# A change to a kernel

A Trainium2 kernel in raw Bass. Each change is traced through the code before it is run; then its result is given, and at the end why.

## The inputs

From the reference program:

~~~python
kernel_name = 'mk_macaron_d1_jaxref_r8_5de910'
_drawn_inputs = setup_inputs
def setup_inputs(seed: int=0):
    np.random.seed(seed)
    _w = jnp.asarray
    def _L0_attn_setup():
        import jax, jax.numpy as jnp
        import numpy as np
        BATCH, SEQ, D_MODEL, STATE_DIM = (8, 256, 128, 128)
        def _cayley_circulant_eigenvalues(a_params, n):
            half_n = n // 2
            a_full = jnp.zeros((n,), dtype=a_params.dtype)
            a_full = a_full.at[1:half_n].set(a_params[:half_n - 1])
            a_full = a_full.at[half_n + 1:].set(-a_params[:half_n - 1][::-1])
            omega = jnp.fft.fft(a_full).imag
            w2 = omega * omega
            denom = 1.0 + w2
            return ((1.0 - w2) / denom + 1j * (-2.0 * omega / denom)).astype(jnp.complex64)
        key = jax.random.key(seed)
        k1, k2, k3, k4 = jax.random.split(key, 4)
        u = jax.random.normal(k1, (BATCH, SEQ, D_MODEL), dtype=jnp.float32)
        a_params = jax.random.normal(k2, (STATE_DIM // 2,), dtype=jnp.float32) * 0.1
        B_w = jax.random.normal(k3, (STATE_DIM, D_MODEL), dtype=jnp.float32) / np.sqrt(D_MODEL).astype(np.float32)
        C_w = jax.random.normal(k4, (D_MODEL, STATE_DIM), dtype=jnp.float32) / np.sqrt(STATE_DIM).astype(np.float32)
        D = jnp.zeros((D_MODEL,), dtype=jnp.float32)
        return {'u': u, 'a_params': a_params, 'B_w': B_w, 'C_w': C_w, 'D': D}
    _L0_attn_in = _L0_attn_setup()
    def _L0_ffn_setup():
        import jax, jax.numpy as jnp
        import numpy as np
        B, S, D = (4, 256, 128)
        E = 8
        F = 512
        T = B * S
        CAP = 160
        key = jax.random.key(seed)
        k1, k2, k3, k4 = jax.random.split(key, 4)
        inputs = jax.random.normal(k1, (B, S, D), dtype=jnp.float32)
        gate_w = jax.random.normal(k2, (D, E), dtype=jnp.float32) / np.sqrt(D)
        w1 = jax.random.normal(k3, (E, D, F), dtype=jnp.float32) / np.sqrt(D)
        w2 = jax.random.normal(k4, (E, F, D), dtype=jnp.float32) / np.sqrt(F)
        return {'inputs': inputs, 'gate_w': gate_w, 'w1': w1, 'w2': w2}
    _L0_ffn_in = _L0_ffn_setup()
    _d = {'L0_attn_u': _L0_attn_in['u'], 'L0_attn_a_params': _L0_attn_in['a_params'], 'L0_attn_B_w': _L0_attn_in['B_w'], 'L0_attn_C_w': _L0_attn_in['C_w'], 'L0_attn_D': _L0_attn_in['D'], 'L0_ffn_gate_w': _L0_ffn_in['gate_w'], 'L0_ffn_w1': _L0_ffn_in['w1'], 'L0_ffn_w2': _L0_ffn_in['w2']}
    _x0 = _d['L0_attn_u']
    _d['L0_attn_u'] = jax.random.normal(jax.random.fold_in(jax.random.key(seed), 1), (8, 512, 128), dtype=_x0.dtype)
    del _x0
    return _d
def setup_inputs(seed=0):
    import zlib
    import numpy as np
    out = dict(_drawn_inputs(seed))
    spreads = {'L0_attn_D': (0.0, 0.8)}
    factors = {}
    for name, (base, spread) in spreads.items():
        noise = np.random.default_rng([zlib.crc32(name.encode()), seed]).standard_normal(out[name].shape)
        drawn = base * np.exp(spread * noise) if base else spread * noise
        out[name] = jnp.asarray(drawn.astype(out[name].dtype))
    for name, factor in factors.items():
        out[name] = (out[name] * factor).astype(out[name].dtype)
    return out
~~~

## The kernel

This version passes the check below. Parts that the changes do not touch are left out, as marked.

~~~python
import concourse.bass as bass
from concourse import mybir
from contextlib import ExitStack
def macaron_moe_ssm_kernel(nc, x_in, x_turned, a_params, b_w, c_w, c_w_turned, d_skip, gate_w, w1, w2,
                           const_center, const_first, const_early, const_late, out):
    F32, F16, BF16, I16, I32, U32 = (mybir.dt.float32, mybir.dt.float16, mybir.dt.bfloat16, mybir.dt.int16,
                                     mybir.dt.int32, mybir.dt.uint32)
    ALU, ACT, AX = mybir.AluOpType, mybir.ActivationFunctionType, mybir.AxisListType.X
    NB, SEQ, D = x_in.shape
    E, _, F = w1.shape
    P = 128
    T = NB * SEQ
    TB = SEQ // P
    NG = SEQ // TB
    PITCH = D + E
    NT = T // P
    CAP = 160
    SLOTS = E * CAP
    NS = SLOTS // P
    FC = F // P
    HC = FC // 2
    Q = 32
    SW = 64
    NSTRIP = SLOTS // SW
    PIECES = [[(0, NB)], [(0, 3), (3, 6), (6, NB)]]
    TURNED = [(0, 4), (4, NB)]
    HALF = NT // 2
    HS = NS // 2
    ROUTE_FROM = PIECES[1][0][1]
    RANKS = [2, 6]
    AHEAD = 4
    ROW_BANK = [3, 3, 3, 3, 2, 3, 2, 3, 2, 3]
    W1_BANK = [0, 1, 0, 1, 0, 1, 3, 3]
    SKIP = 2.0 * T
    EPS = 1e-5
    ctx = ExitStack()
    with ctx:
        def sb(name, shape, dt=F32):
            return ctx.enter_context(nc.sbuf_tensor(name, shape, dt))
        def sem(name):
            return ctx.enter_context(nc.semaphore(name))
        pair = [ctx.enter_context(nc.psum_tensor(f"pair{i}", [P, 1024], F32)) for i in range(4)]
# ... lines 43 to 48 left out
        def part(n):
            at[0] += n
            return ce[:, at[0] - n:at[0]]
# ... lines 52 to 66 left out
        eps = sb("eps", [P, 1])
# ... lines 68 to 106 left out
        xcT = sb("xcT", [P, SLOTS])
        gstat = sb("gstat", [P, NS, 6])
        gmv = sb("gmv", [P, NS, 2])
        gsd = sb("gsd", [P, NS])
        table_load = sb("table_load", [P, 2])
        grs = sb("grs", [P, NS])
        lg = sb("lg", [P, NS, E])
        lgx = sb("lgx", [P, NS])
        pe_ = sb("prob_e", [P, NS, E])
        psm = sb("prob_sum", [P, NS])
        prc = sb("prob_rc", [P, NS])
        gscale = sb("gscale", [P, NS])
        hT = sb("hT", [P, 2, FC, CAP])
        eoT = sb("eoT", [P, SLOTS])
        xnew = sb("xnew", [P, NS, D])
        om = sb("om", [P, 4])
        c1 = sb("c1", [P, TB + 1])
        s1 = sb("s1", [P, TB + 1])
        ct = sb("ct", [P, NG + 1])
        st = sb("st", [P, NG + 1])
        tmp = sb("tmp", [P, 2, NG // 2])
        xj = sb("xj", [P, TB, D])
        xj_part = sb("xj_part", [P, TB, D])
        vt = sb("vt", [P, TB, P])
        gg = sb("gg", [P, 2, PITCH])
        gt_part = sb("gt_part", [P, TB, PITCH])
        gt = sb("gt", [P, TB, PITCH])
# ... lines 134 to 136 left out
        lgs = sb("lgs", [P, NT, E])
        lgu = sb("lgu", [P, NT, E])
        lgy = sb("lgy", [P, NT, E])
        sstat = sb("sstat", [P, 2, TB, 6])
        smv = sb("smv", [P, NB, TB, 2])
        ssd = sb("ssd", [P, NB, TB])
        srs = sb("srs", [P, NB, TB])
        snb = sb("snb", [P, NB, TB])
        u = sb("u", [P, 3, TB, D])
# ... lines 146 to 152 left out
        x1_dram = nc.dram_tensor("x1_scratch", [T, D], F32, kind="Internal").ap()
        x_rows = x_in.rearrange("b s d -> (b s) d")
        out_rows = out.rearrange("b s d -> (b s) d")
        def tiles(rows, b):
            return rows[b * SEQ:(b + 1) * SEQ, :].rearrange("(p c) d -> p c d", c=TB)
        warm_set, eps_set, place_set, d_center = sem("warm_set"), sem("eps_set"), sem("place_set"), sem("d_center")
        d_first, d_early, d_late, d_gate, d_par, d_bw, d_cw, d_cwT, d_dsk = (
            sem(f"d_{n}") for n in ("first", "early", "late", "gate", "par", "bw", "cw", "cwT", "dsk"))
        d_w1 = [sem(f"d_w1_{i}") for i in range(E // 2)]
        d_w2 = [sem(f"d_w2_{i}") for i in range(2)]
        d_xt = [sem(f"d_xt{q}") for q in range(NB // 2)]
        d_x1 = [sem(f"d_x1_{b}") for b in range(NB)]
        d_fill = sem("d_fill")
        d_gather = [sem(f"d_gather{j}") for j in range(NS)]
        d_scatter = sem("d_scatter")
        d_out = sem("d_out")
        pool_set, pool_chain, dve_chain, rev_set = sem("pool_set"), sem("pool_chain"), sem("dve_chain"), sem("rev_set")
        gate_ps, gate_sb, omega_ps = sem("gate_ps"), sem("gate_sb"), sem("omega_ps")
        cg_ps, cg_sb, bh_ps, x0_sb, gh_ps, gg_sb = (sem(n) for n in ("cg_ps", "cg_sb", "bh_ps", "x0_sb", "gh_ps",
                                                                      "gg_sb"))
        xj_r, vt_ps, vt_sb, k_ps, k_sb, k0_sb, gate_parts, out_table = (
            sem(n) for n in ("xj_r", "vt_ps", "vt_sb", "k_ps", "k_sb", "k0_sb", "gate_parts", "out_table"))
        logits, act_chain = sem("logits"), sem("act_chain")
        lgT_ps, lgT_sb = sem("lgT_ps"), sem("lgT_sb")
        def piece(n, k):
            return n * len(PIECES[0]) + k
        def hot_parts(n, k):
            t0, t1 = (b * TB for b in PIECES[n][k])
            return [(t0, (t0 + t1) // 2), ((t0 + t1) // 2, t1)] if n == 0 else [(t0, t1)]
        def parts_before(n, k):
            return sum(len(hot_parts(m, j)) for m in range(2) for j in range(len(PIECES[m])) if (m, j) < (n, k))
        marked, ranked, rank_read, hot, placed, indexed = (sem(n) for n in ("marked", "ranked", "rank_read", "hot",
                                                                            "placed", "indexed"))
        w1c_ps, w1c_sb = sem("w1c_ps"), sem("w1c_sb")
        rated, slotT_ps, slotT_sb, slot_logits = (sem(n) for n in ("rated", "slotT_ps", "slotT_sb", "slot_logits"))
        gsd_r, lg_r, pe_r = (sem(n) for n in ("gsd_r", "lg_r", "pe_r"))
        h_ps, h_sb, eo_ps, eo_sb, row_ps, row_sb = (sem(n) for n in ("h_ps", "h_sb", "eo_ps", "eo_sb", "row_ps",
                                                                     "row_sb"))
        svar, ssd_r, snb_r, u_r = (sem(n) for n in ("svar", "ssd_r", "snb_r", "u_r"))
        uT_ps, uT_sb, v_ps, va_r, z_r = (sem(n) for n in ("uT_ps", "uT_sb", "v_ps", "va_r", "z_r"))
        zs_r, state_r, lag_ps, y_ps, y_read, x2_r = (sem(n) for n in ("zs_r", "state_r", "lag_ps", "y_ps", "y_read",
                                                                      "x2_r"))
        def y_pair(b):
            return pair[b % 2][:, :].rearrange("p (h c) -> p h c", h=2)
        def y_of(b):
            return y_pair(b)[:, :, E:E + 2 * PITCH].rearrange("p h (r c) -> p h r c", c=PITCH)
        def u_gates(b):
            both = pair[b % 2][:, :].rearrange("p (h c) -> p h c", h=2)
            return both[:, :, 0:2 * PITCH + 2 * E].rearrange("p h (k c) -> p h k c", c=E)[:, :, 0::2 * PITCH // E + 1, :]
        def experts_before(j):
            return -(-(j + 1) * P // CAP)
        def tiles_before(e):
            return -(-(e + 1) * CAP // P)
        def steps(text):
            return [(word[0], int(word[1])) for word in text.split()]
        pe_steps = steps("i0 x1 c6 i1 x2 c7 u0 i2 d0 i3 u1 i4 l0 l1 u2 l2 l3 l4 i5 d1 o0 i6 i7 u3 o1 i8 d2 i9 "
                         "l5 l6 l7 l8 l9 u4 o2 d3 u5 o3 d4 o4 u6 o5 d5 u7 o6 d6 o7 d7 o8 o9")
        dve_steps = steps("i0 p0 i1 p1 i2 p2 i3 p3 i4 d0 l0 i5 f0 i6 d1 o0 i7 i8 i9 o1 d2 l1 f1 "
                          "o2 d3 p4 o3 d4 p5 o4 o5 d5 o6 d6 o7 d7 o8 o9 p6")
        act_steps = steps("i0 c6 i1 c7 u0 i2 i3 u1 i4 u2 g0 i5 i6 e0 i7 u3 i8 i9 u4 g1 e1 u5 u6 u7")
        block = ctx.enter_context(nc.Block())
        @block.sync
        def _(sp):
            sp.dma_start(center[:, :], const_center).then_inc(d_center, 16)
            for q in range(NB // 2):
                two = slice(q * 2 * SEQ, (q + 1) * 2 * SEQ)
                sp.dma_start(xt[:, two], x_turned[:, two]).then_inc(d_xt[q], 16)
            sp.dma_start(ce[:, :], const_early).then_inc(d_early, 16)
            for i in range(E // 2):
                h = slice(2 * i, 2 * i + 2)
                sp.dma_start(w1s[:, h, :], w1[h].rearrange("e d f -> d e f")).then_inc(d_w1[i], 16)
            sp.dma_start(bw[:, :], b_w).then_inc(d_bw, 16)
            sp.dma_start(cw[:, :], c_w).then_inc(d_cw, 16)
            sp.dma_start(cwT[:, 0:D], c_w_turned).then_inc(d_cwT, 16)
            sp.dma_start(cl[:, :], const_late).then_inc(d_late, 16)
            for e in range(E):
                sp.dma_start(w2s[:, e, :, :], w2[e].rearrange("(c p) d -> p c d", p=P)).then_inc(d_w2[2 * e // E], 16)
            sp.dma_start(x1_dram, x_rows).then_inc(d_fill, 16)
            sp.wait_ge(d_fill, 16)
            sp.wait_ge(d_scatter, 16 * NS)
            for b in range(NB):
                sp.dma_start(x1[:, b * TB:(b + 1) * TB, :], tiles(x1_dram, b)).then_inc(d_x1[b], 16)
            for b in range(NB):
                sp.wait_ge(x2_r, b + 1)
                sp.dma_start(tiles(out_rows, b), x2[:, b * TB:(b + 1) * TB, :]).then_inc(d_out, 16)
            sp.wait_ge(d_out, 16 * NB)
            sp.wait_ge(d_scatter, 16 * NS * 2)
        @block.gpsimd
        def _(pool):
            links = [0]
            def link(ins):
                links[0] += 1
                ins.then_inc(pool_chain, 1)
                pool.wait_ge(pool_chain, links[0])
            nc.gpsimd.memset(eps[:, :], EPS).then_inc(eps_set, 1)
            for n in range(2):
                for mask in restart[n]:
                    link(nc.gpsimd.memset(mask[:, :, :], 1.0))
                    nc.gpsimd.memset(mask[:, :, 0:1], 0.0)
            pool.wait_ge(d_first, 16)
            nc.gpsimd.tensor_copy(rev_bf[:, :], rev).then_inc(rev_set, 1)
            nc.gpsimd.tensor_copy(ident_bf[:, :], ident)
            pool.wait_ge(d_early, 16)
            nc.gpsimd.tensor_copy(before_bf[:, :], before_p)
            nc.gpsimd.tensor_copy(after_bf[:, :], after_p).then_inc(pool_set, 1)
            nc.gpsimd.tensor_copy(strip_no[:, :, :], iota_strip.unsqueeze(2).broadcast_to([P, NSTRIP, NT]))
            nc.gpsimd.tensor_copy(token_half[:, :], token_code).then_inc(pool_set, 1)
            nc.gpsimd.memset(xg[:, :, :], 0.0).then_inc(pool_set, 1)
            pool.wait_ge(gate_sb, 1)
            nc.gpsimd.tensor_copy(eye_gate[:, 0:D], ident)
            nc.gpsimd.tensor_copy(eye_gate[:, D:PITCH], gate_c[:, 0:E])
            nc.gpsimd.tensor_copy(tab[:, 0:E], gate_c[:, 0:E])
            nc.gpsimd.tensor_copy(tab0[:, PITCH:PITCH + E], gate_c[:, 0:E]).then_inc(gate_parts, 1)
            def gather(n):
                pool.wait_ge(indexed, n + 1)
                pool.wait_ge(pool_set, 3)
                if n == 1:
                    pool.wait_ge(d_out, 16 * NB)
                    pool.wait_ge(row_sb, NS)
                for j in range(NS):
                    pool.indirect_dma_start(xg[:, j, :], None, (x_rows, out_rows)[n],
                                            bass.IndirectOffsetOnAxis(ap=tok[:, j:j + 1], axis=0),
                                            bounds_check=T - 1, oob_is_err=False).then_inc(d_gather[j], 16)
            def scatter(n):
                if n == 0:
                    pool.wait_ge(d_fill, 16)
                for j in range(NS):
                    pool.wait_ge(row_sb, n * NS + j + 1)
                    pool.indirect_dma_start((x1_dram, out_rows)[n],
                                            bass.IndirectOffsetOnAxis(ap=tok[:, j:j + 1], axis=0),
                                            xnew[:, j, :], None,
                                            bounds_check=T - 1, oob_is_err=False).then_inc(d_scatter, 16)
            gather(0)
            scatter(0)
            gather(1)
            scatter(1)
        @block.scalar
        def _(act):
            links = [0]
            def act_link(ins):
                links[0] += 1
                ins.then_inc(act_chain, 1)
                act.wait_ge(act_chain, links[0])
            act.dma_start(gate[:, :], gate_w).then_inc(d_gate, 16)
            act.dma_start(par[:, :], a_params.rearrange("(n o) -> n o", o=1)).then_inc(d_par, 16)
            act.dma_start(cf[:, :], const_first).then_inc(d_first, 16)
            act.dma_start(dsk[:, :], d_skip.rearrange("(n o) -> n o", o=1)).then_inc(d_dsk, 16)
            act.wait_ge(eps_set, 1)
            act_link(nc.scalar.activation(table_load[:, 0:1], eps[:, 0:1], ACT.Ln))
            nc.scalar.activation(table_load[:, 1:2], table_load[:, 0:1], ACT.Exp)
            for k, (b0, b1) in enumerate(TURNED):
                rows = (b1 - b0) * Q
                act.wait_ge(lgT_ps, k + 1)
                nc.scalar.copy(lgT[0:rows, k, :], bank[2 + k][0:rows, :]).then_inc(lgT_sb, 1)
            act.wait_ge(d_early, 16)
            nc.scalar.copy(place_no[:, :, :], iota_place.unsqueeze(2).broadcast_to([P, SW, NT])).then_inc(place_set, 1)
            def copy_w1(e):
                act.wait_ge(w1c_ps, e + 1)
                nc.scalar.copy(w1s[:, e, :], bank[W1_BANK[e]][:, :]).then_inc(w1c_sb, 1)
            for e in range(AHEAD):
                copy_w1(e)
            act.wait_ge(cg_ps, 1)
            nc.scalar.copy(cwT[:, D:D + E], bank[4][:, 0:E]).then_inc(cg_sb, 1)
            act.wait_ge(bh_ps, 1)
            nc.scalar.copy(xj[:, 0, :], bank[6][:, 0:D]).then_inc(x0_sb, 1)
            act.wait_ge(gh_ps, 1)
            nc.scalar.copy(gg[:, :, :], bank[4][:, 0:2 * PITCH].rearrange("p (k c) -> p k c", k=2)).then_inc(gg_sb, 1)
            for e in range(AHEAD, E - 2):
                copy_w1(e)
            def slots(n):
                def slot_in(j):
                    act.wait_ge(slotT_ps, n * NS + j + 1)
                    nc.scalar.copy(xcT[:, j * P:(j + 1) * P],
                                   bank[j % 2][:, 0:P]).then_inc(slotT_sb, 1)
                def relu(e):
                    for half in range(2):
                        act.wait_ge(h_ps, n * 2 * E + 2 * e + half + 1)
                        if e >= 2:
                            act.wait_ge(eo_ps, n * E + e - 1)
                        nc.scalar.activation(hT[:, e % 2, half * HC:(half + 1) * HC, :],
                                             bank[4 + half][:, 0:HC * CAP]
                                             .rearrange("p (c s) -> p c s", c=HC), ACT.Relu).then_inc(h_sb, 1)
                for kind, i in act_steps:
                    if kind == "i":
                        slot_in(i)
                    elif kind == "c":
                        if n == 0:
                            copy_w1(i)
                    elif kind == "g":
                        js = slice(i * HS, (i + 1) * HS)
                        act.wait_ge(rated, n * NS + (i + 1) * HS)
                        act_link(nc.scalar.activation(gsd[:, js], gmv[:, js, 1], ACT.Ln, bias=eps[:, 0:1]))
                        nc.scalar.activation(grs[:, js], gsd[:, js], ACT.Exp, scale=-0.5).then_inc(gsd_r, 1)
                    elif kind == "e":
                        js = slice(i * HS, (i + 1) * HS)
                        act.wait_ge(lg_r, 2 * n + i + 1)
                        nc.scalar.activation(pe_[:, js, :], lg[:, js, :], ACT.Exp).then_inc(pe_r, 1)
                    else:
                        relu(i)
            slots(0)
            act.wait_ge(vt_ps, 1)
            nc.scalar.copy(vt[:, :, :], bank[5][:, :].rearrange("p (j f) -> p j f", j=TB)).then_inc(vt_sb, 1)
            act.wait_ge(k_ps, 1)
            nc.scalar.copy(tab[:, E + PITCH:E + 2 * PITCH], bank[4][:, PITCH:2 * PITCH])
            nc.scalar.copy(tab[:, E + 2 * PITCH:E + 4 * PITCH], bank[6][:, 0:2 * PITCH]).then_inc(k_sb, 1)
            def copy_uT(b):
                act.wait_ge(uT_ps, b + 1)
                if b >= 2:
                    act.wait_ge(lag_ps, b - 1)
                nc.scalar.copy(uT[:, b % 2, :], bank[4][:, :]).then_inc(uT_sb, 1)
            def deviation(b):
                act.wait_ge(svar, b + 1)
                act_link(nc.scalar.activation(ssd[:, b, :], smv[:, b, :, 1], ACT.Ln, bias=eps[:, 0:1]))
                nc.scalar.activation(srs[:, b, :], ssd[:, b, :], ACT.Exp, scale=-0.5).then_inc(ssd_r, 1)
            def normalise(b):
                act.wait_ge(snb_r, b + 1)
                if b >= 3:
                    act.wait_ge(uT_ps, b - 2)
                for c in range(TB):
                    ins = nc.scalar.activation(u[:, b % 3, c, :], x1[:, b * TB + c, :], ACT.Identity,
                                               bias=snb[:, b, c:c + 1], scale=srs[:, b, c:c + 1])
                ins.then_inc(u_r, 1)
            def copy_gates(b):
                act.wait_ge(y_ps, b + 1)
                if b < NB - 1:
                    act.wait_ge(x2_r, b + 1)
                nc.scalar.copy(lgu[:, b * TB:(b + 1) * TB, :].rearrange("p (h r) e -> p h r e", h=2), u_gates(b))
                nc.scalar.copy(lgy[:, b * TB:(b + 1) * TB, :].rearrange("p (h r) e -> p h r e", h=2),
                               y_of(b)[:, :, :, D:PITCH]).then_inc(y_read, 1)
            deviation(0)
# ... lines 383 to 391 left out
                    normalise(i + 2)
                if i >= 1:
                    copy_gates(i - 1)
                if i + 3 < NB:
                    deviation(i + 3)
            copy_gates(NB - 1)
            slots(1)
        @block.vector
        def _(dve):
            links = [0]
            def link(ins):
                links[0] += 1
                ins.then_inc(dve_chain, 1)
                dve.wait_ge(dve_chain, links[0])
            V = nc.vector
            V.memset(ones_bf[:, :], 1.0)
# ... lines 408 to 410 left out
            V.tensor_copy(gate_c[:, 0:E], bank[5][:, 0:E]).then_inc(gate_sb, 1)
            def powers(c, s, first, last):
                for level in range(first, last):
                    m = 1 << level
                    V.tensor_scalar(tmp[:, 0, 0:m], s[:, 1:m + 1], s[:, m:m + 1], None, ALU.mult)
                    link(V.tensor_scalar(tmp[:, 1, 0:m], c[:, 1:m + 1], s[:, m:m + 1], None, ALU.mult))
                    V.scalar_tensor_tensor(c[:, m + 1:2 * m + 1], c[:, 1:m + 1], c[:, m:m + 1], tmp[:, 0, 0:m],
                                           ALU.mult, ALU.subtract)
                    link(V.scalar_tensor_tensor(s[:, m + 1:2 * m + 1], s[:, 1:m + 1], c[:, m:m + 1],
                                                tmp[:, 1, 0:m], ALU.mult, ALU.add))
            def eigenvalues():
                dve.wait_ge(omega_ps, 1)
                link(V.tensor_copy(om[:, 0:1], bank[5][:, E:E + 1]))
                link(V.tensor_tensor(om[:, 1:2], om[:, 0:1], om[:, 0:1], ALU.mult))
                link(V.tensor_scalar(om[:, 2:3], om[:, 1:2], 1.0, None, ALU.add))
                link(V.reciprocal(om[:, 3:4], om[:, 2:3]))
                link(V.tensor_scalar(om[:, 2:3], om[:, 1:2], -1.0, 1.0, ALU.mult, ALU.add))
                V.tensor_tensor(c1[:, 1:2], om[:, 2:3], om[:, 3:4], ALU.mult)
                link(V.scalar_tensor_tensor(s1[:, 1:2], om[:, 0:1], -2.0, om[:, 3:4], ALU.mult, ALU.mult))
                V.memset(ct[:, 0:1], 1.0)
                V.memset(st[:, 0:1], 0.0)
                powers(c1, s1, 0, 2)
                V.tensor_copy(ct[:, 1:2], c1[:, TB:TB + 1])
                V.tensor_copy(st[0:P // 2, 1:2], s1[0:P // 2, TB:TB + 1])
                link(V.tensor_scalar(st[P // 2:P, 1:2], s1[P // 2:P, TB:TB + 1], -1.0, None, ALU.mult))
            def lagged_inputs():
                dve.wait_ge(x0_sb, 1)
                for k in range(1, TB):
                    ins = V.tensor_scalar(xj_part[:, k, :], bank[6][:, D:2 * D], s1[:, k:k + 1], None, ALU.mult)
                link(ins)
                for k in range(1, TB):
                    ins = V.scalar_tensor_tensor(xj[:, k, :], bank[6][:, 0:D], c1[:, k:k + 1], xj_part[:, k, :],
                                                 ALU.mult, ALU.subtract)
                ins.then_inc(xj_r, 1)
            def outward_tables():
                dve.wait_ge(gate_parts, 1)
                dve.wait_ge(d_dsk, 16)
                dve.wait_ge(k_sb, 1)
                link(V.scalar_tensor_tensor(tab[:, E:E + PITCH], eye_gate[:, :], dsk[:, 0:1], bank[4][:, 0:PITCH],
                                            ALU.mult, ALU.add))
                V.tensor_copy(tab0[:, 0:PITCH], tab[:, E:E + PITCH]).then_inc(k0_sb, 1)
                dve.wait_ge(gg_sb, 1)
                for k in range(TB - 1):
                    back = TB - 1 - k
                    ins = V.tensor_scalar(gt_part[:, k, :], gg[:, 1, :], s1[:, back:back + 1], None, ALU.mult)
                link(ins)
                for k in range(TB - 1):
                    back = TB - 1 - k
                    V.scalar_tensor_tensor(gt[:, k, :], gg[:, 0, :], c1[:, back:back + 1], gt_part[:, k, :],
                                           ALU.mult, ALU.subtract)
                ins = V.tensor_copy(gt[:, TB - 1, :], gg[:, 0, :])
                ins.then_inc(out_table, 1)
            def rate(logits_in, t0, wd):
                ts = slice(t0, t0 + wd)
                def by_batch(a):
                    return a.rearrange("p (b c) e -> p b c e", c=TB)
                link(V.reduce_max(top[:, ts].rearrange("p (b c) -> p b c", c=TB), logits_in, axis=AX))
                return V.tensor_tensor(by_batch(is_top[:, ts, :]), logits_in,
                                       by_batch(top[:, ts].unsqueeze(2).broadcast_to([P, wd, E])), ALU.is_equal)
            def choose(n, k, t0, wd):
                first = PIECES[n][k][0] * TB
                ts = slice(t0, t0 + wd)
                link(V.tensor_tensor(key[:, ts, :], is_top[:, ts, :],
                                     rev_bf[:, :].unsqueeze(1).broadcast_to([P, wd, E]), ALU.mult))
                link(V.reduce_max(top_key[:, ts], key[:, ts, :], axis=AX))
                return V.tensor_tensor(chosen[n][k][:, :, t0 - first:t0 - first + wd].rearrange("p e t -> p t e"),
                                       key[:, ts, :], top_key[:, ts].unsqueeze(2).broadcast_to([P, wd, E]), ALU.is_equal)
            def mark(n, k, parts=(True, True)):
                b0, b1 = PIECES[n][k]
                if n == 0:
                    for g, (g0, g1_) in enumerate(TURNED):
                        dve.wait_ge(logits, 1 + g)
                        nb = g1_ - g0
                        turned = bank[2 + g][:, 0:TB * nb * Q].rearrange("p (c b q) -> p b c q", b=nb, q=Q)
                        ins = rate(turned[:, :, :, 0:E], g0 * TB, nb * TB)
                        link(ins)
                        ins = choose(n, k, g0 * TB, nb * TB)
                    link(ins)
                else:
                    wd = (b1 - b0) * TB
                    if parts[0]:
                        dve.wait_ge(y_read, b1)
                        ts = slice(b0 * TB, b1 * TB)
                        link(V.tensor_tensor(lgy[:, ts, :], lgy[:, ts, :],
                                             srs[:, b0:b1, :].rearrange("p b r -> p (b r)").unsqueeze(2)
                                             .broadcast_to([P, wd, E]), ALU.mult))
                        link(V.tensor_tensor(lgs[:, ts, :], lgy[:, ts, :], lgu[:, ts, :], ALU.add))
                        link(rate(lgs[:, b0 * TB:b1 * TB, :].rearrange("p (b c) e -> p b c e", c=TB), b0 * TB, wd))
                    if not parts[1]:
                        return
                    link(choose(n, k, b0 * TB, wd))
                count_up(n, k)
            def count_up(n, k):
                V.tensor_tensor_scan(counted[n][k][:, :, :].rearrange("p e t -> p (e t)"),
                                     restart[n][k][:, :, :].rearrange("p e t -> p (e t)"),
                                     chosen[n][k][:, :, :].rearrange("p e t -> p (e t)"), 0.0,
                                     ALU.mult, ALU.add).then_inc(marked, 1)
            def make_hot(n, k, parts=(True, True)):
                b0, b1 = PIECES[n][k]
                wd = (b1 - b0) * TB
                ts = slice(b0 * TB, b1 * TB)
                if parts[0]:
# ... lines 513 to 516 left out
                    rank = bank[RANKS[n]][:, 0:wd * E].rearrange("p (e t) -> p e t", e=E)
                    V.tensor_tensor(own_count[:, :, ts], rank, chosen[n][k][:, :, :], ALU.mult).then_inc(rank_read, 1)
                    dve.wait_ge(rank_read, piece(n, k) + 1)
                    link(V.reduce_sum(count[:, ts], own_count[:, :, ts].rearrange("p e t -> p t e"), axis=AX))
# ... lines 521 to 538 left out
            def index(n):
                dve.wait_ge(placed, n + 1)
                link(V.tensor_copy(code_odd[:, :], bank[7][SW:2 * SW, 0:NSTRIP]))
                link(V.tensor_tensor(code_all[:, :], bank[7][0:SW, 0:NSTRIP], code_odd[:, :], ALU.add))
                code = code_all[:, :]
                V.tensor_scalar(unfilled[:, :], code, 0.0, SKIP / (HALF * P), ALU.is_equal, ALU.mult)
                link(V.tensor_scalar(below[:, :], code, -1.0, -1.0, ALU.mult, ALU.add))
                V.scalar_tensor_tensor(tok_low[:, :], code, -1.0, below[:, :], ALU.add, ALU.max)
                link(V.scalar_tensor_tensor(tok_high[:, :], code, 0.0, unfilled[:, :], ALU.is_lt, ALU.add))
                if n == 1:
                    dve.wait_ge(d_scatter, 16 * NS)
                for r in range(P // SW):
                    ins = V.scalar_tensor_tensor(tok[r * SW:(r + 1) * SW, :], tok_high[:, r::P // SW], float(HALF * P),
                                                 tok_low[:, r::P // SW], ALU.mult, ALU.add)
                ins.then_inc(indexed, 1)
            def slots(n):
                def slot_in(j):
                    dve.wait_ge(d_gather[j], 16 * (n + 1))
                    link(V.bn_stats(gstat[:, j, :], xg[:, j, :]))
                    V.bn_aggr(gmv[:, j, :], gstat[:, j, :]).then_inc(rated, 1)
                def half_prob(i):
                    js = slice(i * HS, (i + 1) * HS)
                    dve.wait_ge(gsd_r, 2 * n + i + 1)
                    dve.wait_ge(slot_logits, 2 * n + i + 1)
                    link(V.tensor_tensor(lg[:, js, :], bank[2][:, i * HS * E:(i + 1) * HS * E]
                                         .rearrange("p (t e) -> p t e", e=E),
                                         grs[:, js].unsqueeze(2).broadcast_to([P, HS, E]), ALU.mult))
                    link(V.reduce_max(lgx[:, js], lg[:, js, :], axis=AX))
                    V.tensor_tensor(lg[:, js, :], lg[:, js, :], lgx[:, js].unsqueeze(2).broadcast_to([P, HS, E]),
                                    ALU.subtract).then_inc(lg_r, 1)
                def half_prob_end(i):
                    js = slice(i * HS, (i + 1) * HS)
                    dve.wait_ge(pe_r, 2 * n + i + 1)
                    link(V.reduce_sum(psm[:, js], pe_[:, js, :], axis=AX))
                    link(V.reciprocal(prc[:, js], psm[:, js]))
                    link(V.scalar_tensor_tensor(gscale[:, js], grs[:, js], 0.5, prc[:, js], ALU.mult, ALU.mult))
                for kind, i in dve_steps:
                    if kind == "i":
                        slot_in(i)
                    elif kind == "l":
                        half_prob(i)
                    elif kind == "d":
                        dve.wait_ge(eo_ps, n * E + i + 1)
                        V.tensor_copy(eoT[:, i * CAP:(i + 1) * CAP], bank[6 + i % 2][:, 0:CAP]).then_inc(eo_sb, 1)
                    elif kind == "f":
                        half_prob_end(i)
                    elif kind == "p":
                        if n == 0:
                            powers(ct, st, i, i + 1)
                            if i + 1 == NG.bit_length() - 1:
                                V.memset(z[:, 0:1], 0.0)
                    else:
                        dve.wait_ge(row_ps, n * NS + i + 1)
                        V.scalar_tensor_tensor(xnew[:, i, :], bank[ROW_BANK[i]][:, 0:P],
                                               gscale[:, i:i + 1], xg[:, i, :], ALU.mult, ALU.add).then_inc(row_sb, 1)
            V.memset(c1[:, 0:1], 1.0)
            V.memset(s1[:, 0:1], 0.0)
            eigenvalues()
            dve.wait_ge(rev_set, 1)
            mark(0, 0)
            make_hot(0, 0)
            index(0)
            lagged_inputs()
            slots(0)
            outward_tables()
            def stats(b):
                dve.wait_ge(d_x1[b], 16)
                for c in range(TB):
                    ins = V.bn_stats(sstat[:, b % 2, c, :], x1[:, b * TB + c, :])
                link(ins)
                for c in range(TB):
                    ins = V.bn_aggr(smv[:, b, c, :], sstat[:, b % 2, c, :])
                ins.then_inc(svar, 1)
            def shift(b):
                dve.wait_ge(svar, b + 1)
                dve.wait_ge(ssd_r, b + 1)
                V.scalar_tensor_tensor(snb[:, b, :], smv[:, b, :, 0], -1.0, srs[:, b, :],
                                       ALU.mult, ALU.mult).then_inc(snb_r, 1)
            def halves():
                for h in range(2):
                    yield (slice((1 - h) * P // 2, (2 - h) * P // 2), slice(h * P // 2, (h + 1) * P // 2))
            def turn_back(b):
                dve.wait_ge(v_ps, b + 1)
                V.tensor_tensor(va[:, :], bank[5][:, 0:NG], ct[:, 0:NG], ALU.mult)
                for src, dst in halves():
                    ins = V.tensor_tensor(vb[dst, :], bank[5][src, 0:NG], st[src, 0:NG], ALU.mult)
                ins.then_inc(va_r, 1)
            def carry(b):
                dve.wait_ge(va_r, b + 1)
                V.tensor_tensor_scan(z[:, 1:NG + 1], va[:, :], vb[:, :], 0.0, ALU.add, ALU.subtract).then_inc(z_r, 1)
                dve.wait_ge(z_r, b + 1)
                for src, dst in halves():
                    V.tensor_tensor(zs[dst, :], z[src, 0:NG], st[src, 0:NG], ALU.mult)
                V.tensor_tensor(zc[:, :], z[:, 0:NG], ct[:, 0:NG], ALU.mult).then_inc(zs_r, 1)
            def turn_forth(b):
                dve.wait_ge(zs_r, b + 1)
                if b >= 2:
                    dve.wait_ge(y_ps, b - 1)
                V.tensor_tensor(state[:, b % 2, :], zc[:, :], zs[:, :], ALU.add).then_inc(state_r, 1)
            def add_back(b):
                dve.wait_ge(y_ps, b + 1)
                if b == NB - 1:
                    dve.wait_ge(y_read, NB)
                V.tensor_tensor(x2[:, b * TB:(b + 1) * TB, :].rearrange("p (h r) d -> p h r d", h=2), y_of(b)[:, :, :, 0:D],
                                x1[:, b * TB:(b + 1) * TB, :].rearrange("p (h r) d -> p h r d", h=2),
                                ALU.add).then_inc(x2_r, 1)
            stats(0)
            shift(0)
# ... lines 647 to 675 left out
        def _(pe):
            M = nc.tensor.matmul
            def keep_warm(n, to=4):
                for _ in range(n):
                    M(bank[to][:, :], ones_bf[:, :], warm_in[:, :], start=True, stop=True)
# ... lines 681 to 687 left out
            def omega():
                pe.wait_ge(d_first, 16)
                pe.wait_ge(d_par, 16)
                M(bank[5][:, E:E + 1], sines[0:P // 2, :], par[:, :], start=True, stop=True).then_inc(omega_ps, 1)
            def gate_turned(k):
                for j, b in enumerate(range(*TURNED[k])):
                    pe.wait_ge(d_xt[b // 2], 16)
                    ins = M(bank[2 + k][j * Q:(j + 1) * Q, :], gate_c[:, :], xt[:, b * SEQ:(b + 1) * SEQ],
                            start=True, stop=True)
                ins.then_inc(lgT_ps, 1)
            def turn_logits(k):
                rows = (TURNED[k][1] - TURNED[k][0]) * Q
                pe.wait_ge(lgT_sb, k + 1)
                for c in range(TB):
                    ins = nc.tensor.transpose(bank[2 + k][:, c * rows:(c + 1) * rows],
                                              lgT[0:rows, k, :].rearrange("q (p c) -> q c p", c=TB)[:, c, :],
                                              ident[0:rows, 0:rows])
                ins.then_inc(logits, 1)
            def center_w1(e0, e1):
                for e in range(e0, e1):
                    if e % 2 == 0:
# ... lines 709 to 740 left out
            def slots(n):
                for kind, i in pe_steps:
                    if kind == "x":
                        if n == 1:
                            keep_warm(i)
                    elif kind == "c":
                        if n == 0:
                            center_w1(i, i + 1)
                    elif kind == "i":
                        pe.wait_ge(d_gather[i], 16 * (n + 1))
                        if i >= 2:
                            pe.wait_ge(slotT_sb, n * NS + i - 1)
                        elif n == 0:
                            pe.wait_ge(w1c_sb, E - 3 + i)
                        nc.tensor.transpose(bank[i % 2][:, 0:P], xg[:, i, :], ident)\
                            .then_inc(slotT_ps, 1)
                    elif kind == "l":
                        pe.wait_ge(slotT_sb, n * NS + i + 1)
                        pe.wait_ge(indexed, n + 1)
                        ins = M(bank[2][:, i * E:(i + 1) * E], xcT[:, i * P:(i + 1) * P], gate_c[:, 0:E],
                                start=True, stop=True)
                        if i % HS == HS - 1:
                            ins.then_inc(slot_logits, 1)
                    elif kind == "u":
                        pe.wait_ge(slotT_sb, n * NS + tiles_before(i))
                        for half in range(2):
                            if i >= 1:
                                pe.wait_ge(h_sb, n * 2 * E + 2 * (i - 1) + half + 1)
                            for c in range(HC):
                                ch = half * HC + c
                                ins = M(bank[4 + half][:, c * CAP:(c + 1) * CAP],
                                        w1s[:, i, ch * P:(ch + 1) * P], xcT[:, i * CAP:(i + 1) * CAP],
                                        start=True, stop=True)
                            ins.then_inc(h_ps, 1)
                    elif kind == "d":
                        if n == 0 and i % (E // 2) == 0:
                            pe.wait_ge(d_w2[i // (E // 2)], 16 * (E // 2))
                        pe.wait_ge(h_sb, n * 2 * E + 2 * i + 2)
                        if i >= 2:
                            pe.wait_ge(eo_sb, n * E + i - 1)
                        for c in range(FC):
                            ins = M(bank[6 + i % 2][:, 0:CAP], w2s[:, i, c, :], hT[:, i % 2, c, :],
                                    start=(c == 0), stop=(c == FC - 1))
                        ins.then_inc(eo_ps, 1)
                    else:
                        pe.wait_ge(eo_sb, n * E + min(E, experts_before(i)))
                        if i == 0 and n == 0:
                            pe.wait_ge(w1c_sb, E)
                        if ROW_BANK[i] == 2:
                            pe.wait_ge(lg_r, 2 * n + 2)
                        if ROW_BANK[i] in ROW_BANK[0:i]:
                            pe.wait_ge(row_sb, n * NS + max(j for j in range(i) if ROW_BANK[j] == ROW_BANK[i]) + 1)
                        nc.tensor.transpose(bank[ROW_BANK[i]][:, 0:P], eoT[:, i * P:(i + 1) * P], ident)\
                            .then_inc(row_ps, 1)
# ... lines 795 to 818 left out
            def turn_u(b):
                pe.wait_ge(u_r, b + 1)
                if b >= 1:
                    pe.wait_ge(uT_sb, b)
                for c in range(TB):
                    ins = nc.tensor.transpose(bank[4][:, c * P:(c + 1) * P], u[:, b % 3, c, :], ident)
                ins.then_inc(uT_ps, 1)
            def group_sums(b):
                pe.wait_ge(uT_sb, b + 1)
                if b >= 1:
                    pe.wait_ge(va_r, b)
                for c in range(TB):
                    ins = M(bank[5][:, 0:NG], vt[:, TB - 1 - c, :],
                            uT[:, b % 2, c * P:(c + 1) * P], start=(c == 0), stop=(c == TB - 1))
                ins.then_inc(v_ps, 1)
# ... lines 834 to 893 left out
def shape_constants(np, P, E, SW, NSTRIP, NT):
# ... lines 895 to 900 left out
    TB = 4
# ... lines 902 to 904 left out
    first = np.concatenate([eye, sines, np.tile(E - np.arange(E), (P, 1))], axis=1)
    early = np.concatenate([
        (n[:, None] < n[None, :]).astype(float), (n[:, None] > n[None, :]).astype(float),
        np.tile(np.arange(SW), (P, 1)), np.tile(np.arange(NSTRIP), (P, 1)), token_code], axis=1)
# ... lines 909 to 917 left out
    return tuple(a.astype(np.float32) for a in (eye - 1.0 / P, first, early, late))
def kernel(**inputs):
# ... lines 920 to 922 left out
    ins = {n: np.ascontiguousarray(inputs[n]) for n in (
        "L0_attn_u", "L0_attn_a_params", "L0_attn_B_w", "L0_attn_C_w", "L0_attn_D", "L0_ffn_gate_w", "L0_ffn_w1", "L0_ffn_w2")}
# ... lines 925 to 933 left out
    args = [nc.dram_tensor(n, a.shape, mybir.dt.from_np(a.dtype), kind="ExternalInput").ap()
            for n, a in arrays.items()]
    out = nc.dram_tensor("out", shape, mybir.dt.float32, kind="ExternalOutput").ap()
# ... lines 937 to 940 left out
~~~

## The check

Each version is built for the chip and then run in the instruction-level simulator with its race detector on. The run must end, and the outputs must be finite and agree with the reference within bounds. A version can fail by a data race, a semaphore race, a deadlock, NaN or inf, wrong values, a read of memory that it has not written, or a refusal by the build. The simulator fills memory that was never written with NaN and refuses most reads of bytes that still belong to an earlier tile.

## Change 1, to the kernel above

~~~diff
--- before.py
+++ after.py
@@ -110,6 +110,8 @@
         gsd = sb("gsd", [P, NS])
         table_load = sb("table_load", [P, 2])
         grs = sb("grs", [P, NS])
+        grs_part = sb("grs_part", [P, NS])
+        grs_bits = sb("grs_bits", [P, NS], I32)
         lg = sb("lg", [P, NS, E])
         lgx = sb("lgx", [P, NS])
         pe_ = sb("prob_e", [P, NS, E])
@@ -122,9 +124,10 @@
         om = sb("om", [P, 4])
         c1 = sb("c1", [P, TB + 1])
         s1 = sb("s1", [P, TB + 1])
-        ct = sb("ct", [P, NG + 1])
-        st = sb("st", [P, NG + 1])
-        tmp = sb("tmp", [P, 2, NG // 2])
+        turns = sb("turns", [P, 2, NG + 1])
+        ct, st = turns[:, 0, :], turns[:, 1, :]
+        tmp = sb("tmp", [P, 2, TB // 2])
+        turn_part = sb("turn_part", [P, 2, 2, NG // 2])
         xj = sb("xj", [P, TB, D])
         xj_part = sb("xj_part", [P, TB, D])
         vt = sb("vt", [P, TB, P])
@@ -172,7 +175,7 @@
                                                                       "gg_sb"))
         xj_r, vt_ps, vt_sb, k_ps, k_sb, k0_sb, gate_parts, out_table = (
             sem(n) for n in ("xj_r", "vt_ps", "vt_sb", "k_ps", "k_sb", "k0_sb", "gate_parts", "out_table"))
-        logits, act_chain = sem("logits"), sem("act_chain")
+        logits, turn_r, turns_r = sem("logits"), sem("turn_r"), sem("turns_r")
         lgT_ps, lgT_sb = sem("lgT_ps"), sem("lgT_sb")
         def piece(n, k):
             return n * len(PIECES[0]) + k
@@ -185,7 +188,7 @@
                                                                             "placed", "indexed"))
         w1c_ps, w1c_sb = sem("w1c_ps"), sem("w1c_sb")
         rated, slotT_ps, slotT_sb, slot_logits = (sem(n) for n in ("rated", "slotT_ps", "slotT_sb", "slot_logits"))
-        gsd_r, lg_r, pe_r = (sem(n) for n in ("gsd_r", "lg_r", "pe_r"))
+        lg_r, pe_r = (sem(n) for n in ("lg_r", "pe_r"))
         h_ps, h_sb, eo_ps, eo_sb, row_ps, row_sb = (sem(n) for n in ("h_ps", "h_sb", "eo_ps", "eo_sb", "row_ps",
                                                                      "row_sb"))
         svar, ssd_r, snb_r, u_r = (sem(n) for n in ("svar", "ssd_r", "snb_r", "u_r"))
@@ -207,9 +210,9 @@
             return [(word[0], int(word[1])) for word in text.split()]
         pe_steps = steps("i0 x1 c6 i1 x2 c7 u0 i2 d0 i3 u1 i4 l0 l1 u2 l2 l3 l4 i5 d1 o0 i6 i7 u3 o1 i8 d2 i9 "
                          "l5 l6 l7 l8 l9 u4 o2 d3 u5 o3 d4 o4 u6 o5 d5 u7 o6 d6 o7 d7 o8 o9")
-        dve_steps = steps("i0 p0 i1 p1 i2 p2 i3 p3 i4 d0 l0 i5 f0 i6 d1 o0 i7 i8 i9 o1 d2 l1 f1 "
-                          "o2 d3 p4 o3 d4 p5 o4 o5 d5 o6 d6 o7 d7 o8 o9 p6")
-        act_steps = steps("i0 c6 i1 c7 u0 i2 i3 u1 i4 u2 g0 i5 i6 e0 i7 u3 i8 i9 u4 g1 e1 u5 u6 u7")
+        dve_steps = steps("i0 i1 i2 i3 i4 d0 r0 l0 i5 f0 i6 d1 o0 i7 i8 i9 r1 o1 d2 l1 f1 "
+                          "o2 d3 o3 d4 o4 o5 d5 o6 d6 o7 d7 o8 o9")
+        act_steps = steps("i0 c6 i1 c7 u0 i2 i3 u1 i4 u2 i5 i6 e0 i7 u3 i8 i9 u4 e1 u5 u6 u7")
         block = ctx.enter_context(nc.Block())
         @block.sync
         def _(sp):
@@ -263,6 +266,16 @@
             nc.gpsimd.tensor_copy(eye_gate[:, D:PITCH], gate_c[:, 0:E])
             nc.gpsimd.tensor_copy(tab[:, 0:E], gate_c[:, 0:E])
             nc.gpsimd.tensor_copy(tab0[:, PITCH:PITCH + E], gate_c[:, 0:E]).then_inc(gate_parts, 1)
+            pool.wait_ge(turn_r, 1)
+            G = nc.gpsimd
+            for level in range(NG.bit_length() - 1):
+                m = 1 << level
+                G.tensor_scalar(turn_part[:, 0, :, 0:m], turns[:, :, 1:m + 1], st[:, m:m + 1], None, ALU.mult)
+                link(G.tensor_scalar(turn_part[:, 1, :, 0:m], turns[:, :, 1:m + 1], ct[:, m:m + 1], None, ALU.mult))
+                G.tensor_tensor(ct[:, m + 1:2 * m + 1], turn_part[:, 1, 0, 0:m], turn_part[:, 0, 1, 0:m], ALU.subtract)
+                link(G.tensor_tensor(st[:, m + 1:2 * m + 1], turn_part[:, 1, 1, 0:m], turn_part[:, 0, 0, 0:m],
+                                     ALU.add))
+            G.memset(z[:, 0:1], 0.0).then_inc(turns_r, 1)
             def gather(n):
                 pool.wait_ge(indexed, n + 1)
                 pool.wait_ge(pool_set, 3)
@@ -288,18 +301,12 @@
             scatter(1)
         @block.scalar
         def _(act):
-            links = [0]
-            def act_link(ins):
-                links[0] += 1
-                ins.then_inc(act_chain, 1)
-                act.wait_ge(act_chain, links[0])
             act.dma_start(gate[:, :], gate_w).then_inc(d_gate, 16)
             act.dma_start(par[:, :], a_params.rearrange("(n o) -> n o", o=1)).then_inc(d_par, 16)
             act.dma_start(cf[:, :], const_first).then_inc(d_first, 16)
             act.dma_start(dsk[:, :], d_skip.rearrange("(n o) -> n o", o=1)).then_inc(d_dsk, 16)
             act.wait_ge(eps_set, 1)
-            act_link(nc.scalar.activation(table_load[:, 0:1], eps[:, 0:1], ACT.Ln))
-            nc.scalar.activation(table_load[:, 1:2], table_load[:, 0:1], ACT.Exp)
+            nc.scalar.activation(table_load[:, 0:1], eps[:, 0:1], ACT.Exp)
             for k, (b0, b1) in enumerate(TURNED):
                 rows = (b1 - b0) * Q
                 act.wait_ge(lgT_ps, k + 1)
@@ -338,11 +345,6 @@
                     elif kind == "c":
                         if n == 0:
                             copy_w1(i)
-                    elif kind == "g":
-                        js = slice(i * HS, (i + 1) * HS)
-                        act.wait_ge(rated, n * NS + (i + 1) * HS)
-                        act_link(nc.scalar.activation(gsd[:, js], gmv[:, js, 1], ACT.Ln, bias=eps[:, 0:1]))
-                        nc.scalar.activation(grs[:, js], gsd[:, js], ACT.Exp, scale=-0.5).then_inc(gsd_r, 1)
                     elif kind == "e":
                         js = slice(i * HS, (i + 1) * HS)
                         act.wait_ge(lg_r, 2 * n + i + 1)
@@ -350,6 +352,7 @@
                     else:
                         relu(i)
             slots(0)
+            nc.scalar.activation(table_load[:, 1:2], eps[:, 0:1], ACT.Sqrt)
             act.wait_ge(vt_ps, 1)
             nc.scalar.copy(vt[:, :, :], bank[5][:, :].rearrange("p (j f) -> p j f", j=TB)).then_inc(vt_sb, 1)
             act.wait_ge(k_ps, 1)
@@ -362,8 +365,7 @@
                 nc.scalar.copy(uT[:, b % 2, :], bank[4][:, :]).then_inc(uT_sb, 1)
             def deviation(b):
                 act.wait_ge(svar, b + 1)
-                act_link(nc.scalar.activation(ssd[:, b, :], smv[:, b, :, 1], ACT.Ln, bias=eps[:, 0:1]))
-                nc.scalar.activation(srs[:, b, :], ssd[:, b, :], ACT.Exp, scale=-0.5).then_inc(ssd_r, 1)
+                nc.scalar.activation(ssd[:, b, :], smv[:, b, :, 1], ACT.Sqrt, bias=eps[:, 0:1]).then_inc(ssd_r, 1)
             def normalise(b):
                 act.wait_ge(snb_r, b + 1)
                 if b >= 3:
@@ -395,6 +397,7 @@
                 if i + 3 < NB:
                     deviation(i + 3)
             copy_gates(NB - 1)
+            nc.scalar.activation(table_load[:, 0:1], eps[:, 0:1], ACT.Exp)
             slots(1)
         @block.vector
         def _(dve):
@@ -432,7 +435,7 @@
                 powers(c1, s1, 0, 2)
                 V.tensor_copy(ct[:, 1:2], c1[:, TB:TB + 1])
                 V.tensor_copy(st[0:P // 2, 1:2], s1[0:P // 2, TB:TB + 1])
-                link(V.tensor_scalar(st[P // 2:P, 1:2], s1[P // 2:P, TB:TB + 1], -1.0, None, ALU.mult))
+                V.tensor_scalar(st[P // 2:P, 1:2], s1[P // 2:P, TB:TB + 1], -1.0, None, ALU.mult).then_inc(turn_r, 1)
             def lagged_inputs():
                 dve.wait_ge(x0_sb, 1)
                 for k in range(1, TB):
@@ -491,8 +494,8 @@
                     if parts[0]:
                         dve.wait_ge(y_read, b1)
                         ts = slice(b0 * TB, b1 * TB)
-                        link(V.tensor_tensor(lgy[:, ts, :], lgy[:, ts, :],
-                                             srs[:, b0:b1, :].rearrange("p b r -> p (b r)").unsqueeze(2)
+                        link(V.tensor_tensor(lgu[:, ts, :], lgu[:, ts, :],
+                                             ssd[:, b0:b1, :].rearrange("p b r -> p (b r)").unsqueeze(2)
                                              .broadcast_to([P, wd, E]), ALU.mult))
                         link(V.tensor_tensor(lgs[:, ts, :], lgy[:, ts, :], lgu[:, ts, :], ALU.add))
                         link(rate(lgs[:, b0 * TB:b1 * TB, :].rearrange("p (b c) e -> p b c e", c=TB), b0 * TB, wd))
@@ -556,9 +559,19 @@
                     dve.wait_ge(d_gather[j], 16 * (n + 1))
                     link(V.bn_stats(gstat[:, j, :], xg[:, j, :]))
                     V.bn_aggr(gmv[:, j, :], gstat[:, j, :]).then_inc(rated, 1)
+                def rsqrt(i):
+                    js = slice(i * HS, (i + 1) * HS)
+                    y, v, a = grs[:, js], gsd[:, js], grs_part[:, js]
+                    dve.wait_ge(rated, n * NS + (i + 1) * HS)
+                    link(V.tensor_scalar(v, gmv[:, js, 1], EPS, None, ALU.add))
+                    link(V.tensor_scalar(grs_bits[:, js], v.bitcast(I32), 1, None, ALU.logical_shift_right))
+                    link(V.tensor_scalar(y.bitcast(I32), grs_bits[:, js], -1.0, float(0x5f3759df), ALU.mult, ALU.add))
+                    for _ in range(3):
+                        link(V.tensor_tensor(a, y, y, ALU.mult))
+                        link(V.scalar_tensor_tensor(a, a, -0.5, v, ALU.mult, ALU.mult))
+                        link(V.scalar_tensor_tensor(y, a, 1.5, y, ALU.add, ALU.mult))
                 def half_prob(i):
                     js = slice(i * HS, (i + 1) * HS)
-                    dve.wait_ge(gsd_r, 2 * n + i + 1)
                     dve.wait_ge(slot_logits, 2 * n + i + 1)
                     link(V.tensor_tensor(lg[:, js, :], bank[2][:, i * HS * E:(i + 1) * HS * E]
                                          .rearrange("p (t e) -> p t e", e=E),
@@ -575,6 +588,8 @@
                 for kind, i in dve_steps:
                     if kind == "i":
                         slot_in(i)
+                    elif kind == "r":
+                        rsqrt(i)
                     elif kind == "l":
                         half_prob(i)
                     elif kind == "d":
@@ -582,11 +597,6 @@
                         V.tensor_copy(eoT[:, i * CAP:(i + 1) * CAP], bank[6 + i % 2][:, 0:CAP]).then_inc(eo_sb, 1)
                     elif kind == "f":
                         half_prob_end(i)
-                    elif kind == "p":
-                        if n == 0:
-                            powers(ct, st, i, i + 1)
-                            if i + 1 == NG.bit_length() - 1:
-                                V.memset(z[:, 0:1], 0.0)
                     else:
                         dve.wait_ge(row_ps, n * NS + i + 1)
                         V.scalar_tensor_tensor(xnew[:, i, :], bank[ROW_BANK[i]][:, 0:P],
@@ -600,6 +610,7 @@
             index(0)
             lagged_inputs()
             slots(0)
+            dve.wait_ge(turns_r, 1)
             outward_tables()
             def stats(b):
                 dve.wait_ge(d_x1[b], 16)
@@ -612,6 +623,7 @@
             def shift(b):
                 dve.wait_ge(svar, b + 1)
                 dve.wait_ge(ssd_r, b + 1)
+                link(V.reciprocal(srs[:, b, :], ssd[:, b, :]))
                 V.scalar_tensor_tensor(snb[:, b, :], smv[:, b, :, 0], -1.0, srs[:, b, :],
                                        ALU.mult, ALU.mult).then_inc(snb_r, 1)
             def halves():
~~~

### Trace

**1. The diff, hunk by hunk.**
- New `grs_part` and `grs_bits` (I32), each `[P, 10]`.
- `turns` `[P,2,129]` holds `ct` and `st` as views; `tmp` shrinks to `[P,2,2]`; `turn_part` `[P,2,2,64]` is new.
- `act_chain` and `gsd_r` go; `turn_r` and `turns_r` come.
- `dve_steps` loses the p's and gains `r0`, `r1`; `act_steps` loses `g0`, `g1`.
- GpSimd gets the seven-level doubling of `turns` and the `z[:, 0:1]` memset.
- ScalarE loses Ln/Exp pairs; `deviation` is now one Sqrt into `ssd`; three dummy activations go to `table_load`.
- VectorE: `turn_r` increment, `mark` scales `lgu` by `ssd`, `rsqrt` is new, a `turns_r` wait, and a reciprocal in `shift`.

**2. Small tables.** `powers` is now called only as `powers(c1, s1, 0, 2)`: m = 1, 2, so `tmp[:, 0, 0:2]` fits in TB // 2 = 2. Here `c1[:, 3:5]` is the last write, within TB + 1 = 5.

**3. Doubling on GpSimd, by hand.** NG = 128, `NG.bit_length() - 1` = 7 levels.
- Level 0, m = 1: `turn_part[:, 0, :, 0:1]` = (ct1·st1, st1·st1) and `turn_part[:, 1, :, 0:1]` = (ct1·ct1, st1·ct1). `ct[:, 2:3]` = ct1² − st1²; `st[:, 2:3]` = st1·ct1 + ct1·st1.
- Level 3, m = 8: reads 1..8, writes 9..16.
- Level 6, m = 64: reads 1..64, writes 65..128. Column 128 is the last of 129, and `turn_part` is filled exactly to 64.

The formulas are those of angle addition. All operands are SBUF fp32, with `[P, 1]` pointer scalars, so no PSUM reaches GpSimd.

**4. Is the first `tensor_scalar` of a level ordered before its reader?** Only the second is linked. The Trainium skill's GPSIMD page warns that consecutive instructions are no barrier between cores, but each core takes its own 16 partitions in FIFO order, and an instruction completes only when all eight cores are done. Completion of the second therefore covers the first. Every operand here spans 0..127 at the same partitions, so no core reads another core's bytes. The unlinked `ct` write is covered in the same way by the linked `st` write before the next level reads `turns[:, :, 1:m + 1]`, and the overwrite of `turn_part` follows that wait too.

**5. Who writes `turns` before GpSimd reads it?** Columns read first are 1. VectorE writes `ct[:, 1:2]`, `st[0:64, 1:2]`, `st[64:128, 1:2]`, the last with `.then_inc(turn_r, 1)`. VectorE is strict FIFO, so the increment stands behind the two copies and the memsets of column 0. Their sources come from linked `powers`. GpSimd has `pool.wait_ge(turn_r, 1)`. The removed `link` guarded only later VectorE reads of `ct` and `st`, which now wait otherwise.

**6. Readers of `ct`, `st`, `z`.** `turn_back` and `carry` are called after `dve.wait_ge(turns_r, 1)`. The increment is on the z memset, after the last link. Every printed read of the tables is behind that wait. The `z[:, 0:1]` element is not written by the scan, which writes `z[:, 1:NG + 1]`.

**7. Can the new GpSimd wait form a cycle?** It stands after `gate_parts` and before `gather(0)`. `turn_r` comes from `eigenvalues()`, which waits only for `omega_ps`; that needs `d_first` and `d_par`, loads issued at the start of ScalarE. `rev_set` was incremented earlier on GpSimd. `turns_r` is waited for after `slots(0)`, which already needs `gather(0)`, later on GpSimd than the memset. No cycle appears.

**8. `rsqrt` semaphores.** `r0` follows i4: rated = 5, wait is 0·10 + 5. `r1` follows i9: wait 10. In the second pass the waits are 15 and 20, with i4 and i9 already issued. The wait on the engine's own increments is always met. `half_prob` no longer needs `gsd_r`; `grs` comes from a linked write on VectorE itself.

**9. `rsqrt` arithmetic.** v = variance + 1e-5, positive. The shift has int32 in and out, exact in raw-bit mode; the immediate is the integer 1. Then bits·(−1.0) + 1597463007 goes through fp32. For v near 1, bits >> 1 is about 532676608 and the sum about 1.065e9, where fp32 steps are 64 to 128: a relative error in the guess of order 1e-5, against about 3% of the method itself. It fits int32. Is three steps enough? 3% → 0.15% → about 4e-6 → fp32 rounding. The sequence a = y², a = −0.5·a·v, y = (a + 1.5)·y is Newton's. For unfilled slots in the first pass v is 1e-5, still normal. All steps are linked.

**10. ScalarE after the removals.** `e0` waits for `lg_r`, which follows VectorE's reads of the older `pe_` (f0 of the previous pass) on the same queue. Dropping `g` removes the `rated` wait; `slot_in` and `relu` have their own `slotT_ps`, `h_ps`, `eo_ps`. VectorE at `l0` needs `slot_logits` 1: TensorE's l4 needs ScalarE's i4 and stands behind u2, which needs h_sb from u1; none needs VectorE beyond steps before l0. At `f0`, `e0` sits behind ScalarE's i6: TensorE's i5 d1 o0 i6 need eo_sb 1, given by d0. It moves. `l5` on bank 2 stays ordered behind `l0`: o1 waits for `row_sb` 1, and o0 follows l0 on VectorE.

**11. `ssd`, `srs` and `mark`.** `deviation(b)` writes `ssd[:, b, :]` after `svar`. `shift(b)` waits for `ssd_r` b + 1, links the reciprocal, then raises `snb_r`, so `normalise` sees both `srs` and `snb`. In `mark(1, k)` the sum is now lgu·ssd + lgy, the former lgy·srs + lgu multiplied by ssd > 0 per token; the printed consumer, `rate`, takes only the maximum over E. `dve.wait_ge(y_read, b1)` covers the ScalarE writes of both `lgu` and `lgy`, and VectorE has waited for `ssd_r` in `shift` before. Could the old name hold a logarithm still? No: Sqrt writes it now.

**12. `table_load` and space.** Column 0 is written twice by ScalarE, a FIFO queue, with a round trip through other engines between. `eps` was awaited by `eps_set`. Growth is about 0.6 KiB per partition.

**13. Left-out lines.** `make_hot`, `place` and `read_out` are partly unseen, as is the stepping of `shift`; nothing is claimed of them.

**14. Forecast.** No fault was found. The riskiest new access is VectorE's read of GpSimd's `turns` and `z`, closed by `dve.wait_ge(turns_r, 1)`. The remaining doubt is the integer arithmetic in `rsqrt`, whose values stay in range. The version is expected to pass.

Verdict before the run: it passes the check (chance of passing: 85 in 100).

### Result

The version passed the check.

## Why change 1 passed

A near version failed with a data race:

~~~text
RaceCondition: Single-core race (core 0)
READ(gmv) without proper synchronization with prior op WRITE(gmv) which is DVE instruction #72, but this READ is only synchronized with DVE instructions through #71.
Prior Instruction I-740 : DVE BNStatsAggregate wait:S[dve_chain]>=35 out=[dt.float32@gmv_set+8:[[20, 128], [1, 2]]] in=[dt.float32@gstat_set+24:[[60, 128], [1, 6]]]  update:S[rated]++1
[cut]
~~~

From that version to this one:

~~~diff
--- before.py
+++ after.py
@@ -563,4 +563,5 @@
                     js = slice(i * HS, (i + 1) * HS)
                     y, v, a = grs[:, js], gsd[:, js], grs_part[:, js]
+                    dve.wait_ge(rated, n * NS + (i + 1) * HS)
                     link(V.tensor_scalar(v, gmv[:, js, 1], EPS, None, ALU.add))
                     link(V.tensor_scalar(grs_bits[:, js], v.bitcast(I32), 1, None, ALU.logical_shift_right))
~~~

The riskiest place is `rsqrt`: VectorE now reads `gmv` itself. In `slot_in` only `bn_stats` is linked; `V.bn_aggr(...)` only increments `rated`. Before the change ScalarE read `gmv`, behind `act.wait_ge(rated, n * NS + (i + 1) * HS)` in step g. The change removes that step and puts `dve.wait_ge(rated, n * NS + (i + 1) * HS)` before the first `tensor_scalar`. At `r0` it needs 5, at `r1` 10, then 15 and 20.

The near version differs by this one line. Its message names the pair's write: `gmv_set+8`, fed by `gstat_set+24`. At 2 and 6 elements per slot that is slot 4, the last aggregate before `r0`, DVE instruction #72; the read was synchronized only through #71. Likely the read is `gmv[:, js, 1]` in `rsqrt(0)`, since the read's instruction is not printed.

The rule is in the message, and the Trainium skill's VectorE page agrees that the DRAIN does not make a same-engine read-after-write safe. That page also says one intervening VectorE op removes the stale read; `d0` lies between `i4` and `r0`, yet the checker still refuses. At `r1`, directly after `i9`, nothing intervenes; on a chip that is not run.

The trace in hindsight. Step 8 touched the deciding line, with the right values 5, 10, 15 and 20, but tested only whether the wait is met; it never said that the wait orders the unlinked `bn_aggr` write of `gmv` before the read. Step 14 ranked `turns` riskiest instead. Step 11 is false in "takes only the maximum over E": `rate` also compares every logit with that maximum by `ALU.is_equal`; scaling by a positive `ssd` keeps the winner. The other numbers recount, including 608 bytes of growth. Step 11's order of `shift` before `mark` rests on left-out lines. Step 13 calls `place` and `read_out` partly unseen, but no printed line has a function of either name. The result settles step 14's doubt about the integer guess, in the simulator.

To carry over. When a read moves onto the engine that wrote the bytes, check that the last unlinked write before it is still covered by a semaphore wait on that engine. Queue order on VectorE does not replace that wait.
